# A change to a kernel

A Trainium2 kernel in raw Bass. Each change is traced through the code before it is run; then its result is given, and at the end why.

## The reference

~~~python
import numpy as np
import jax
import jax.numpy as jnp
def _softmax(x, axis=-1):
    return jax.nn.softmax(x, axis=axis)
def _gelu(x):
    return jax.nn.gelu(x, approximate=True)
def _silu(x):
    return jax.nn.silu(x)
def _sigmoid(x):
    return jax.nn.sigmoid(x)
def _layernorm(x, axis=-1, eps=1e-05):
    m = jnp.mean(x, axis=axis, keepdims=True)
    v = jnp.var(x, axis=axis, keepdims=True)
    return (x - m) / jnp.sqrt(v + eps)
def _scatter_add(tgt, idx, src, axis=0):
    return tgt.at[idx].add(src)
def _segment_sum(src, seg, n):
    return jax.ops.segment_sum(src, seg, n)
kernel_name = 'mk_prb_d1_jaxref_r2_d10c29'
def setup_inputs(seed: int=0):
    np.random.seed(seed)
    _w = jnp.asarray
    def _L0_attn_setup():
        import jax, jax.numpy as jnp
        import numpy as np
        B, S, D, H = (4, 1024, 512, 16)
        HD = D // H
        key = jax.random.key(seed)
        ks = jax.random.split(key, 5)
        s = 1.0 / np.sqrt(D)
        return {'x': jax.random.normal(ks[0], (B, S, D), dtype=jnp.float32), 'W_attn': jax.random.normal(ks[1], (D, 3 * D), dtype=jnp.float32) * s, 'b_attn': jnp.zeros((3 * D,), dtype=jnp.float32), 'W_proj': jax.random.normal(ks[2], (D, D), dtype=jnp.float32) * s, 'b_proj': jnp.zeros((D,), dtype=jnp.float32)}
    _L0_attn_in = _L0_attn_setup()
    def _L0_ffn_setup():
        import jax, jax.numpy as jnp
        import numpy as np
        BLOCK = 16
        _GRID = jnp.array([0.0, 0.5, 1.0, 1.5, 2.0, 3.0, 4.0, 6.0], dtype=jnp.float32)
        _MID = jnp.array([0.25, 0.75, 1.25, 1.75, 2.5, 3.5, 5.0], dtype=jnp.float32)
        def fp4_quant_dequant(x):
            shape = x.shape
            xb = x.reshape(shape[:-1] + (shape[-1] // BLOCK, BLOCK))
            scale = jnp.max(jnp.abs(xb), axis=-1, keepdims=True) / 6.0
            scale = jnp.maximum(scale, jnp.float32(1e-12))
            xn = xb / scale
            idx = jnp.searchsorted(_MID, jnp.abs(xn))
            q = _GRID[idx] * jnp.sign(xn) * scale
            return q.reshape(shape)
        def fp4_linear(x, w):
            xq = fp4_quant_dequant(x)
            wq = fp4_quant_dequant(w)
            return jnp.einsum('bsk,nk->bsn', xq, wq)
        key = jax.random.key(seed)
        k1, k2, k3, k4 = jax.random.split(key, 4)
        H, I = (512, 1408)
        x = jax.random.normal(k1, (4, 2048, H), dtype=jnp.float32)
        w_gate = jax.random.normal(k2, (I, H), dtype=jnp.float32) * 0.02
        w_up = jax.random.normal(k3, (I, H), dtype=jnp.float32) * 0.02
        w_down = jax.random.normal(k4, (H, I), dtype=jnp.float32) * 0.02
        return {'x': x, 'w_gate': w_gate, 'w_up': w_up, 'w_down': w_down}
    _L0_ffn_in = _L0_ffn_setup()
    _d = {'L0_attn_x': _L0_attn_in['x'], 'L0_attn_W_attn': _L0_attn_in['W_attn'], 'L0_attn_b_attn': _L0_attn_in['b_attn'], 'L0_attn_W_proj': _L0_attn_in['W_proj'], 'L0_attn_b_proj': _L0_attn_in['b_proj'], 'L0_ffn_w_gate': _L0_ffn_in['w_gate'], 'L0_ffn_w_up': _L0_ffn_in['w_up'], 'L0_ffn_w_down': _L0_ffn_in['w_down']}
    _x0 = _d['L0_attn_x']
    _d['L0_attn_x'] = jax.random.normal(jax.random.fold_in(jax.random.key(seed), 1), (8, 1024, 512), dtype=_x0.dtype)
    del _x0
    return _d
def reference(L0_attn_x, L0_attn_W_attn, L0_attn_b_attn, L0_attn_W_proj, L0_attn_b_proj, L0_ffn_w_gate, L0_ffn_w_up, L0_ffn_w_down):
    def _L0_attn_ref(x, W_attn, b_attn, W_proj, b_proj):
        import jax, jax.numpy as jnp
        import numpy as np
        B, S, D, H = (4, 1024, 512, 16)
        HD = D // H
        Bx, Sx, Dx = x.shape
        qkv = x @ W_attn + b_attn
        q, k, v = jnp.split(qkv, 3, axis=-1)
        q = q.reshape(Bx, Sx, H, HD).transpose(0, 2, 1, 3)
        k = k.reshape(Bx, Sx, H, HD).transpose(0, 2, 1, 3)
        v = v.reshape(Bx, Sx, H, HD).transpose(0, 2, 1, 3)
        att = jnp.einsum('bhqd,bhkd->bhqk', q, k) * HD ** (-0.5)
        causal = jnp.tril(jnp.ones((Sx, Sx), dtype=bool))
        att = jnp.where(causal[None, None], att, -jnp.inf)
        att = jax.nn.softmax(att, axis=-1)
        y = jnp.einsum('bhqk,bhkd->bhqd', att, v)
        y = y.transpose(0, 2, 1, 3).reshape(Bx, Sx, Dx)
        return y @ W_proj + b_proj
    def _L0_ffn_ref(x, w_gate, w_up, w_down):
        import jax, jax.numpy as jnp
        import numpy as np
        BLOCK = 16
        _GRID = jnp.array([0.0, 0.5, 1.0, 1.5, 2.0, 3.0, 4.0, 6.0], dtype=jnp.float32)
        _MID = jnp.array([0.25, 0.75, 1.25, 1.75, 2.5, 3.5, 5.0], dtype=jnp.float32)
        def fp4_quant_dequant(x):
            shape = x.shape
            xb = x.reshape(shape[:-1] + (shape[-1] // BLOCK, BLOCK))
            scale = jnp.max(jnp.abs(xb), axis=-1, keepdims=True) / 6.0
            scale = jnp.maximum(scale, jnp.float32(1e-12))
            xn = xb / scale
            idx = jnp.searchsorted(_MID, jnp.abs(xn))
            q = _GRID[idx] * jnp.sign(xn) * scale
            return q.reshape(shape)
        def fp4_linear(x, w):
            xq = fp4_quant_dequant(x)
            wq = fp4_quant_dequant(w)
            return jnp.einsum('bsk,nk->bsn', xq, wq)
        gate = fp4_linear(x, w_gate)
        y = fp4_linear(x, w_up)
        h = jax.nn.silu(gate) * y
        return fp4_linear(h, w_down)
    x = L0_attn_x
    xn = _layernorm(x, axis=-1)
    x = x + _L0_attn_ref(xn, L0_attn_W_attn, L0_attn_b_attn, L0_attn_W_proj, L0_attn_b_proj) + _L0_ffn_ref(xn, L0_ffn_w_gate, L0_ffn_w_up, L0_ffn_w_down)
    return x
_drawn_inputs = setup_inputs
def setup_inputs(seed=0):
    import zlib
    import numpy as np
    out = dict(_drawn_inputs(seed))
    spreads = {'L0_attn_b_attn': (0.0, 0.1), 'L0_attn_b_proj': (0.0, 0.1)}
    factors = {}
    for name, (base, spread) in spreads.items():
        noise = np.random.default_rng([zlib.crc32(name.encode()), seed]).standard_normal(out[name].shape)
        drawn = base * np.exp(spread * noise) if base else spread * noise
        out[name] = jnp.asarray(drawn.astype(out[name].dtype))
    for name, factor in factors.items():
        out[name] = (out[name] * factor).astype(out[name].dtype)
    return out
~~~

## The kernel

This version passes the check below. Parts that the changes do not touch are left out, as marked.

~~~python
from contextlib import ExitStack
import concourse.bass as bass
from concourse import mybir
P = 128
ALU = mybir.AluOpType
ACT = mybir.ActivationFunctionType
AX = mybir.AxisListType
F32 = mybir.dt.float32
F32R = mybir.dt.float32r
BF16 = mybir.dt.bfloat16
HEADS = 16
EPS = 1e-5
# ... lines 13 to 17 left out
class Memory:
    def __init__(self, nc):
        self.nc, self.top, self.start = nc, -(-nc.sbuf_base // 32) * 32, {}
    def after(self, name, shape, dt=F32):
        self.start[name] = self.top
        size = 4 if dt in (F32, F32R) else 2
        for n in shape[1:]:
            size *= n
        self.top += -(-size // 32) * 32
        return self.nc.alloc_sbuf_tensor_at(name, shape, dt, offset=self.start[name])
    def over(self, name, shape, dt, below, skip=0):
        return self.nc.alloc_sbuf_tensor_at(name, shape, dt, offset=self.start[below] + skip)
# ... lines 30 to 36 stand in the diff
    ST = S // P
    HG = P // HD
    G = HEADS // HG
    PAIRS = HEADS // 2
    HP = 2 * HD
    QC = 512
    NQ = S // QC
    PER = QC // P
    NQK = 2 * G * NQ
# ... lines 46 to 50 left out
    NPARTS = sum(len(parts) for parts in PARTS)
    PART0 = [sum(len(parts) for parts in PARTS[:kt]) for kt in range(ST + 1)]
# ... lines 53 to 55 left out
    for kt in range(RINGED - 1):
        PT0[kt] = 2 * P * sum(ST - k for k in range(kt))
    PT0[RINGED - 1] = PT0[1]
    PT_COLS = 2 * P * sum(ST - k for k in range(RINGED - 1))
    TAIL0 = {kt: 2 * P * sum(ST - k for k in range(RINGED, kt)) for kt in range(RINGED, ST)}
    TAIL = 2 * P * sum(ST - k for k in range(RINGED, ST))
# ... lines 62 to 65 left out
    SUMS = sum(summed(p) for p in range(PAIRS))
    TILES = 2 * ST
    TILE = [(h, q) for h in range(2) for t in range(ST // 2) for q in (ST // 2 + t, ST // 2 - 1 - t)]
    SHARE = [2, 3, 3, 2, 2, 2, 2, 0]
    M_UNIT = 2
    EARLY = TILES - sum(SHARE[:M_UNIT + 1])
    DEN_UNIT = 1
    Y_UNIT = ST - 1
    def beside(p, u):
        first = TILES + EARLY + p * TILES + sum(SHARE[:u])
        return [divmod(n, TILES) for n in range(first, first + SHARE[u]) if n < PAIRS * TILES]
    AHEAD = 2 * NQ
    QK = [(g, r, c) for c in range(NQ) for g in range(AHEAD // 2) for r in range(2)]
# ... lines 79 to 85 stand in the diff
    DN = {use: i for i, use in enumerate(DENSE)}
    ND = len(DENSE)
    assert NQ == 2 and XR == PER and AHEAD == ST - XR and len(QK) == NQK and len(PROJ) == NQK + ST + ST - XR
    assert ND % 2 == 0 and (PAIRS * NPARTS) % ST_RING == 0
    F = w_gate.shape[0]
# ... lines 91 to 97 stand in the diff
        return ctx.enter_context(nc.semaphore(name))
    norm_stats = sb("norm_stats", [P, B * ST, 2])
    wa = sb("wa", [P, 2, KC, 3 * D], F32R)
    stack01 = sb("stack01", [P, 2, 4, S], F32R)
    arena = sb("arena", [P, 2, KC, S], F32R)
    stage = sb("stage", [P, 2, 2, QC])
    v = sb("v", [P, ST, D])
# ... lines 105 to 107 left out
    xs = sb("xs", [P, XR, D])
    yt = sb("yt", [P, G, S])
    wp = sb("wp", [P, KC, D])
    bqk = sb("bqk", [P, 2 * G])
    bvc = sb("bvc", [P, KC])
    bp = sb("bp", [P, D])
# ... lines 114 to 117 left out
    rob = sb("rob", [P, 4, D])
# ... lines 119 to 124 left out
    shared.xsc = sb("xsc", [P, 3, D // BLK])
# ... lines 126 to 163 left out
    den_copy = sem("a_den_copy")
    inv_in = sem("a_inv_in")
    last_inverted = sem("a_last_inverted")
    y_div = sem("a_y_div")
    res_in = [sem(f"a_res_in{i}") for i in range(2)]
# ... lines 169 to 175 stand in the diff
    q_full, q_hi, q_lo = sem("a_q_full"), sem("a_q_hi"), sem("a_q_lo")
    q_out = [sem(f"a_q_out{i}") for i in range(2)]
    wgu_in = sem("a_wgu_in")
    wd_in = sem("a_wd_in")
    ONE = 1
    LOOPED = [*x_in, bn_part, bn_tile, var_eps, rstd, normed, kept, d_full, t_full, t_hi, t_lo, qk_hi, qk_lo, *qk_out,
              v_done, *stack_in, s_full, s_max, m_full, m_hi, m_lo, m_in, st_full, st_exp, pv_done, summed_up, den_full,
              den_copy, den_in, inverted, last_inverted, inv_out, inv_in, y_div, *res_in, o_res, o_sum, *o_out,
# ... lines 184 to 190 stand in the diff
        s = p % SLOTS
        return stack01[:, s] if s < 2 else arena[:, s - 2]
    def bank(kind, i):
        return ps_dense[:, DN[kind, i] % 2]
# ... lines 195 to 197 left out
    def v_head(t, p, h):
        first = (2 * p + h) * HD
        return v[:, t, first:first + HD]
# ... lines 201 to 212 left out
    def y_rows(h, s):
        first = (h + 2 * s) * HD
        return slice(first, first + HD)
# ... lines 216 to 222 left out
        return ps_dense[:, 1] if p % 2 == 0 else ps_y[:, :]
    def den_bank(p):
        return ps_dense[:, 0] if p < PAIRS - 1 else ps_s[:, 0:QC]
    NDEN = PAIRS - 1
# ... lines 227 to 239 stand in the diff
        eng.wait_ge(d_full, ONE + b * ND + DN[kind, i] + 1)
    def x_bank(t):
        return ps_st[:, t % ST_RING]
    HALVES = [(use, half) for use in PROJ for half in (0, 1)][-3 - TILES:-3]
    FIRST = {half: n for n, half in enumerate(HALVES)}
    NEEDS = {("QK", i): (c + 1) * PER for i, (_, _, c) in enumerate(QK)}
    NEEDS.update({("V", t): t + 1 for t in range(ST)})
    def batches(eng, body):
# ... lines 248 to 253 stand in the diff
                sp.wait_ge(w_lo, k - 1)
            sp.dma_start(w_stage(k), w_attn[k * P:(k + 1) * P, :]).then_inc(w_load[k % 2], DMA)
        rows = w_proj.rearrange("(k p) n -> p k n", p=P)
        sp.dma_start(wp[:, :, :], rows).then_inc(b_load, DMA)
        sp.dma_start(bqk[:, :], b_attn[0:2 * D].rearrange("(g p) -> p g", p=P),
                     allow_slow_non_contiguous=True).then_inc(b_load, DMA)
        sp.dma_start(bvc[:, :], b_attn[2 * D:3 * D].rearrange("(g p) -> p g", p=P),
                     allow_slow_non_contiguous=True).then_inc(b_load, DMA)
        sp.dma_start(bp[:, :], b_proj.unsqueeze(0).to_broadcast([P, D])).then_inc(b_load, DMA)
# ... lines 263 to 265 left out
        sp.dma_start(ones_scratch.rearrange("o (t n) -> (o t) n", n=HD), ones[0:2 * S // HD, :]).then_inc(ones_out, DMA)
        sp.wait_ge(ones_out, DMA)
        def load_x(b, t):
            sp.wait_ge(t_hi, ONE + b * ST + max(t - XR + 1, 0))
# ... lines 270 to 286 stand in the diff
            def stack_loads(p):
                g, o = p * 2 // HG, p * 2 % HG * HD
                loads = [(stack(p)[j * HD:(j + 1) * HD, 2 * r:2 * r + 2],
                          qk_scratch[r, part, g, o:o + HP].rearrange("(h d) n -> d h n", h=2))
                         for r, parts in ((0, (0, 1, 0)), (1, (0, 0, 1))) for j, part in enumerate(parts)]
                loads.append((stack(p)[KS:KM, 2:4], ones_scratch.unsqueeze(1).to_broadcast([2, 2, S])))
# ... lines 293 to 300 left out
            loaded = sp.snap(ONE + b * (PAIRS // SLOTS) * LOADS * DMA)
            for s in range(SLOTS):
                sp.wait_ge(stack_in[s], loaded)
            waiting = stack_loads(0) + stack_loads(1)
            for i, (g, r, c) in enumerate(QK):
# ... lines 306 to 312 stand in the diff
                for _ in range(LOADS_AFTER.get(i, 0)):
                    load(*waiting.pop(0))
                if i == 6:
                    store_unit(0)
                    if final:
# ... lines 318 to 324 stand in the diff
            later = stack_loads(2) + stack_loads(3)
            sp.wait_ge(v_done, ONE + b * ST + ST)
            load(*later.pop(LOADS - 1))
            sent = sp.snap(ONE + b * (NQK // 2) * DMA + (NQK // 2) * DMA)
# ... lines 329 to 332 left out
            def den_rows(p):
                sp.wait_ge(den_copy, ONE + b * NDEN + p + 1)
                for r in range(2 * 2):
                    rows = QC // den.shape[1]
                    sp.dma_start(den[r * rows:(r + 1) * rows, :],
                                 dn[r * HD:r * HD + 1].rearrange("o (a k) -> o a k", k=den.shape[1])).then_inc(den_in, DMA)
            def spread(p):
                sp.wait_ge(inverted, ONE + b * NDEN + p + 1)
                sp.dma_start(inv_scratch.rearrange("h (a k) -> (h a) k", k=den.shape[1]), inv[:, :]).then_inc(inv_out, DMA)
                sp.wait_ge(inv_out, ONE + b * NDEN * DMA + (p + 1) * DMA)
                for r in range(2 * 2):
                    sp.dma_start(ob[r * HD:(r + 1) * HD, 0],
                                 inv_scratch[r // 2, r % 2 * QC:(r % 2 + 1) * QC].unsqueeze(0).to_broadcast([HD, QC]))\
                      .then_inc(inv_in, DMA)
            for p in range(PAIRS):
# ... lines 348 to 353 left out
                if p == PAIRS - 3:
                    if final:
                        shared.load_first(sp)
# ... lines 357 to 359 left out
                if p + SLOTS < PAIRS:
                    sp.wait_ge(st_exp, ONE + b * PAIRS * NPARTS + (p + 1) * NPARTS)
                    for args in stack_loads(p + SLOTS):
                        load(*args)
# ... lines 364 to 370 stand in the diff
        pool.memset(causal[:, :], 0.0)
        pool.memset(mx[:, :], 0.0).then_inc(zeroed, 1)
        pool.memset(eps[:, :], EPS)
        pool.memset(mhalf[:, :], -0.5)
# ... lines 375 to 390 left out
        def body(b, final):
            for t in range(XR, ST):
                inv_std(b, t)
            def x_and_bias(t):
                pool.wait_ge(res_in[t % 2], ONE + b * (ST // 2) * DMA + (t // 2 + 1) * DMA)
                nc.gpsimd.tensor_tensor(res[:, t % 2], res[:, t % 2], bp[:, :], ALU.add).then_inc(o_res, 1)
            def sum_up(p, kt):
                pool.wait_ge(st_exp, ONE + b * PAIRS * NPARTS + p * NPARTS + PART0[kt + 1])
                if kt > 1:
                    pool.wait_ge(summed_up, ONE + b * SUMS + p * RINGED + kt)
                both = stage[:, :, :, :].rearrange("p h a n -> p h (a n)")
                cols = slice(kt * P, S)
                if kt == 0:
                    nc.gpsimd.tensor_tensor(both[:, :, 0:P], exps(0)[:, :, 0:P], ones[:, 0:1].unsqueeze(2).to_broadcast([P, 2, P]),
                                            ALU.mult).then_inc(summed_up, 1)
                elif kt == 1:
                    nc.gpsimd.tensor_tensor(both[:, :, cols], exps(0)[:, :, cols], exps(1), ALU.add).then_inc(summed_up, 1)
                else:
                    nc.gpsimd.tensor_tensor(both[:, :, cols], both[:, :, cols], exps(kt), ALU.add).then_inc(summed_up, 1)
            for i in range(2):
                pool.wait_ge(qk_out[i], ONE + b * (NQK // 2) * DMA + (NQK // 2) * DMA)
            for p in range(PAIRS):
                if p == PAIRS - 1 and not final:
                    inv_std(b + 1, 0, XR)
                if p:
                    pool.wait_ge(den_full, ONE + b * PAIRS + p)
                for kt in SUM_ORDER[:summed(p)]:
                    sum_up(p, kt)
            pool.wait_ge(bias_sum, 1)
            for t in range(ST):
                x_and_bias(t)
        batches(pool, body)
    def vector(dve):
        for k in range(KC):
# ... lines 425 to 428 left out
        for k in range(KC):
# ... lines 430 to 442 left out
        def low_of_x(b, t):
            dve.wait_ge(t_hi, ONE + b * ST + t + 1)
            cols = slice(t * P, (t + 1) * P)
            nc.vector.tensor_tensor(arena[:, 1, :, cols], x_bank(t).rearrange("p (k n) -> p k n", k=KC),
# ... lines 447 to 455 left out
        def body(b, final):
# ... lines 457 to 482 left out
            def divide(p):
# ... lines 484 to 488 left out
                first = p % 2 * HP
                for s in range(2):
                    rows = slice(s * HP, (s + 1) * HP)
                    nc.vector.tensor_tensor(by_tile(yt[first:first + HP, p // 2])[:, s::2], by_tile(y_bank(p)[rows]),
# ... lines 493 to 500 left out
                nc.vector.tensor_tensor(ob[:, k % 2], bank("P", k), res[:, k % 2], ALU.add).then_inc(o_sum, 1)
            def low_of_qk(i):
                g, r, c = QK[i]
                dve.wait_ge(qk_hi, ONE + b * NQK + i + 1)
                nc.vector.scalar_tensor_tensor(out=stage[:, i % 2, 1].bitcast(F32R), in0=bank("QK", i),
# ... lines 506 to 508 left out
            def v_of(t):
                filled(dve, b, "V", t)
                nc.vector.tensor_copy(v[:, t], bank("V", t)).then_inc(v_done, 1)
            def link(n, step, ins):
                ins.then_inc(q_chain, 1)
                dve.wait_ge(q_chain, ONE + n * LINKS + step)
            def wide(a):
                return a.unsqueeze(2).to_broadcast([P, NB, BLK])
# ... lines 517 to 523 stand in the diff
                link(n, 2, nc.vector.tensor_scalar(sc[:, 1], sc[:, 0], 1.0 / 6.0, MIN_SCALE, ALU.mult, ALU.max))
                link(n, 3, nc.vector.reciprocal(sc[:, 2], sc[:, 1]))
# ... lines 526 to 532 stand in the diff
                nc.vector.scalar_tensor_tensor(out=d, in0=a, scalar=1.5 * ROUND, in1=d, op0=ALU.max,
                                               op1=ALU.subtract).then_inc(q_d, 1)
# ... lines 535 to 541 stand in the diff
                                        ALU.subtract).then_inc(q_lo, 1)
            def keep():
                dve.wait_ge(rstd, ONE + b * ST + ST)
                nc.vector.tensor_copy(norm_stats[:, bass.ds(b * ST, ST), :], mv[:, :, :]).then_inc(kept, 1)
            aside = {("QK", 0): [(stats, b, 4)], ("QK", 1): [(norm, b, 4), (stats, b, 5)],
                     ("QK", 2): [(norm, b, 5), (stats, b, 6)], ("QK", 3): [(norm, b, 6), (stats, b, 7)],
                     ("V", 0): [(norm, b, 7), (keep,)]}
            for use in PROJ:
                kind, i = use
                if (use, 0) in FIRST:
                    row_max(0, FIRST[use, 0])
                if (use, 1) in FIRST:
                    row_max(0, FIRST[use, 1])
                {"T": lambda t: low_of_x(b, t), "QK": low_of_qk, "V": v_of}[kind](i)
                for step, *args in aside.get(use, []):
                    step(*args)
                if use == ("V", 2):
                    scale_unit(0)
                if use == ("QK", 4):
                    round_unit(0)
                if use == ("QK", 5):
# ... lines 563 to 578 stand in the diff
            for n in range(EARLY):
                row_max(1, n)
            for p in range(PAIRS):
                for u in range(ST):
                    tiles = beside(p, u)
# ... lines 584 to 595 left out
                    if p == PAIRS - 1 and u == M_UNIT:
                        if final:
                            shared.quantise_first(dve)
# ... lines 599 to 609 left out
            else:
                shared.low_of_first(dve)
# ... lines 612 to 626 left out
        batches(dve, body)
    def scalar(act):
        for k in range(KC):
            act.wait_ge(w_load[k % 2], (k // 2 + 1) * DMA)
            nc.scalar.activation(wa[:, 0, k], w_stage(k), ACT.Copy).then_inc(w_hi, 1)
        act.wait_ge(w_lo, KC)
        act.wait_ge(b_load, 4 * DMA)
        def high_of_x(b, t):
            act.wait_ge(t_full, ONE + b * ST + t + 1)
            nc.scalar.activation(arena[:, 0, :, t * P:(t + 1) * P],
# ... lines 637 to 673 stand in the diff
                if kind != "QK":
                    continue
                g, r, _ = QK[i]
                act.wait_ge(qk_out[i % 2], ONE + b * (NQK // 2) * DMA + (i // 2) * DMA)
                filled(act, b, "QK", i)
                nc.scalar.activation(stage[:, i % 2, 0].bitcast(F32R), bank("QK", i), ACT.Identity,
                                     bias=bqk[:, r * G + g:r * G + g + 1]).then_inc(qk_hi, 1)
            def load(k):
                t = OUT[k]
                act.wait_ge(o_sum, ONE + b * ST + max(k - 1, 0))
                act.dma_start(res[:, k % 2], x[b, t * P:(t + 1) * P, :]).then_inc(res_in[k % 2], DMA)
            for i in range(2):
                act.wait_ge(q_out[i], ONE + (slot_turns(b, 2 + i) + (i == 0 and final)) * 2 * DMA)
# ... lines 687 to 698 stand in the diff
                    if kt == RINGED - 1:
                        act.wait_ge(pv_done, ONE + b * PAIRS * ST + p * ST + 2)
                        act.wait_ge(summed_up, ONE + b * SUMS + p * RINGED + FREED[1])
                    elif kt < RINGED and p:
# ... lines 703 to 716 left out
            act.wait_ge(den_full, ONE + b * PAIRS + PAIRS)
            for k in range(2):
                load(k)
            if not final:
# ... lines 721 to 730 stand in the diff
                act.wait_ge(o_sum, ONE + b * ST + k + 1)
                act.dma_start(acc[b, t * P:(t + 1) * P, :], ob[:, k % 2]).then_inc(o_out[k % 2], DMA)
                if k + 2 < ST:
                    load(k + 2)
                if k == 0:
                    magnitudes(one)
                if k == 2:
                    magnitudes(two)
                if k == 3:
                    high_of_unit(one)
                if k == 5:
                    high_of_unit(two)
# ... lines 743 to 749 stand in the diff
        pe.wait_ge(consts, 2)
        for k in range(KC):
            pe.wait_ge(bias_cols, k + 1)
            last = nc.tensor.matmul(ps_y[:, :], yt[:, k, 0:P], wp[:, k, :], start=k == 0, stop=k == KC - 1)
        last.then_inc(bias_full, 1)
        def transpose_x(b, t):
            pe.wait_ge(t_lo, ONE + b * ST + max(t - ST_RING + 1, 0))
            pe.wait_ge(normed, ONE + b * ST + t + 1)
            for k in range(KC):
# ... lines 759 to 763 left out
        def body(b, final):
            def emptied(kind, i):
                n = DN[kind, i] - 2
# ... lines 767 to 770 left out
                s, per = {"QK": (qk_lo, NQK), "V": (v_done, ST), "P": (o_sum, ST)}[k]
                pe.wait_ge(s, ONE + b * per + j + 1)
            def split_product(use, left, right):
                terms = [(k, lh, rh) for k in range(KC) for lh, rh in ((0, 0), (0, 1), (1, 0))]
                for n, (k, lh, rh) in enumerate(terms):
                    if n == len(terms) // 2 and (use, 0) in FIRST:
                        scores(0, FIRST[use, 0])
                        mask_scores(0, FIRST[use, 0])
                    last = nc.tensor.matmul(bank(*use), left(lh, k), right(rh, k), start=n == 0, stop=n == len(terms) - 1)
                last.then_inc(d_full, 1)
                if (use, 1) in FIRST:
                    scores(0, FIRST[use, 1])
                    mask_scores(0, FIRST[use, 1])
            def scores(p, n):
# ... lines 785 to 787 left out
                if n == 0:
                    pe.wait_ge(stack_in[p % SLOTS], ONE + b * (PAIRS // SLOTS) * LOADS * DMA
                               + (p // SLOTS + 1) * LOADS * DMA)
                if (n == 0 and p == 1) or (n == 1 and p > 1):
                    pe.wait_ge(m_lo, ONE + b * PAIRS + p)
                if p > 1 and n == EARLY + sum(SHARE[:DEN_UNIT]) + 1:
# ... lines 794 to 802 left out
                h, q = TILE[n]
                nc.tensor.matmul(scores_bank(p, n)[:, q * P:(q + 1) * P], identb[:, :], causal[:, :], start=False,
                                 stop=True).then_inc(s_full, 1)
            def maxima(p):
# ... lines 807 to 813 stand in the diff
                    last = nc.tensor.transpose(ps_y[:, k * P:(k + 1) * P], unit_space[i % 2][:, 1, k * P:(k + 1) * P],
                                               ident[:, :])
                last.then_inc(q_full, 1)
            def transposed_scores(p, kt, i):
# ... lines 818 to 840 left out
            def denominators(p):
                pe.wait_ge(summed_up, ONE + b * SUMS + p * RINGED + summed(p))
                if p + 2 < PAIRS:
                    pe.wait_ge(s_max, ONE + b * PAIRS * TILES + (p + 2) * TILES + EARLY + sum(SHARE[:DEN_UNIT]))
# ... lines 845 to 857 left out
            for use in PROJ:
                kind, i = use
                if kind == "T":
                    transpose_x(b, i)
                    continue
                emptied(*use)
                if NEEDS[use] > split:
                    split = NEEDS[use]
                    pe.wait_ge(t_lo, ONE + b * ST + split)
                if kind == "QK":
                    g, r, c = QK[i]
                    split_product(use, lambda l, k: wa[:, l, k, r * D + g * P:r * D + (g + 1) * P],
                                  lambda l, k: arena[:, l, k, c * QC:(c + 1) * QC])
                else:
                    split_product(use, lambda l, k: arena[:, l, k, i * P:(i + 1) * P],
# ... lines 873 to 881 stand in the diff
            pe.wait_ge(v_done, ONE + b * ST + ST)
            for n in range(EARLY):
                scores(1, n)
                mask_scores(1, n)
# ... lines 886 to 926 left out
            else:
                shared.transpose_first(pe)
# ... lines 929 to 931 left out
                    last = nc.tensor.matmul(bank("P", k), yt[:, g, t * P:(t + 1) * P], wp[:, g, :],
                                            start=g == 0, stop=g == G - 1)
# ... lines 934 to 954 left out
        batches(pe, body)
    def all_quantised(eng):
        for i in range(2):
            eng.wait_ge(q_out[i], ONE + (UNITS + 1 - i) // 2 * 2 * DMA)
    def all_added(eng):
        for i in range(2):
            eng.wait_ge(o_out[i], ONE + B * (ST // 2) * DMA)
    def projected(eng):
        eng.wait_ge(o_sum, ONE + B * ST)
    def x_read(eng):
        eng.wait_ge(t_lo, ONE + B * ST)
    shared.norm_stats, shared.ident = norm_stats, ident
    shared.wgu_in, shared.wd_in = wgu_in, wd_in
    shared.all_quantised, shared.all_added, shared.projected, shared.x_read = all_quantised, all_added, projected, x_read
    return sync, gpsimd, vector, scalar, tensor
def feed_forward(nc, ctx, memory, shared, x, F, acc, wq, out):
    N, D = x.shape
    KC, FC = D // P, F // P
    NT = N // P
    CH = [(f, min(512, F - f)) for f in range(0, F, 512)]
    TR = [(f, min(8, FC - f)) for f in range(0, FC, 8)]
    assert len(CH) == 3 and len(TR) == 2
    X_AT = FC * 3 * 2 // 3
    DMA = 16
    def sem(name):
        return ctx.enter_context(nc.semaphore(name))
    over = memory.over
    wgu = over("wgu", [P, 2, 2 * FC, D], F32R, "wa")
    wd = over("wd", [P, 2, FC, D], F32R, "arena", 2 * 2 * FC * D * 4 - 2 * KC * 3 * D * 4 - 2 * 4 * 2 * D * 4)
    xqt = over("xqt", [P, 2, KC, P], F32R, "v", 3 * D * 2 * 4)
    xt = over("xt", [P, D], F32, "xs")
    xq = over("xq", [P, D], F32, "xs", D * 4)
    xa = over("xa", [P, D], F32, "xs", 2 * D * 4)
    xd = over("xd", [P, D], F32, "xs", 3 * D * 4)
# ... lines 989 to 993 left out
    hqt = over("hqt", [P, 2, FC, P], F32R, "yt")
    at = over("at", [P, D], F32, "yt", 2 * FC * P * 4)
    ot = over("ot", [P, D], F32, "yt", 2 * FC * P * 4 + D * 4)
    silu = over("silu", [P, 3, 512], F32, "wp")
    ident, norm_stats, xsc = shared.ident, shared.norm_stats, shared.xsc
    shared.wd = wd
    ps = ctx.enter_context(nc.psum_tensor("f_ps", [P, 3, 2, 512], F32))
    ps_o = ctx.enter_context(nc.psum_tensor("f_ps_o", [P, D], F32))
# ... lines 1002 to 1015 left out
    def wide(a):
        return a.unsqueeze(2).to_broadcast([P, a.shape[1], BLK])
    LINKS = 5
    def quantise(chain, base, src, t, d, a, sc, scaled, absed, abs_value, done, free=lambda: None,
# ... lines 1020 to 1031 left out
        aside()
        nc.vector.wait_ge(absed, abs_value)
        link(nc.vector.scalar_tensor_tensor(out=d, in0=a, scalar=1.5 * ROUND, in1=t, op0=ALU.max, op1=ALU.add))
        nc.vector.scalar_tensor_tensor(out=d, in0=a, scalar=1.5 * ROUND, in1=d, op0=ALU.max,
                                       op1=ALU.subtract).then_inc(done[0], 1)
# ... lines 1037 to 1050 stand in the diff
            sp.dma_start(xt[:, :], x[bass.ds(t * P, P), :]).then_inc(x_in, DMA)
        def load_acc(t):
            sp.dma_start(at[:, :], acc[bass.ds(t * P, P), :]).then_inc(a_in, DMA)
        def store(t):
            sp.wait_ge(o_add, t + 1)
# ... lines 1056 to 1062 stand in the diff
        load_acc(0)
        for t in range(2, 4):
            sp.wait_ge(x_t, t)
            load_x(t)
        with sp.Fori(4, NT) as t:
# ... lines 1068 to 1076 left out
    def load_first(sp):
        shared.x_read(sp)
        sp.dma_start(xt[:, :], x[0:P, :]).then_inc(x_in, DMA)
    shared.load_first = load_first
    def quantise_x(dve, t):
# ... lines 1082 to 1084 left out
        nc.vector.tensor_scalar(xd[:, :], xt[:, :], norm_stats[:, bass.ds(t, 1), 0], norm_stats[:, bass.ds(t, 1), 1],
# ... lines 1086 to 1089 left out
    def low_of_x(dve, t):
        dve.wait_ge(xt_hi, t + 1)
        nc.vector.tensor_tensor(xqt[:, 1], ps[:, 2, 0].rearrange("p (k n) -> p k n", k=KC),
                                xqt[:, 0].bitcast(F32), ALU.subtract).then_inc(xt_lo, 1)
    def vector(dve):
# ... lines 1095 to 1115 left out
        def step(t, first=False, second=False, last=False):
            if not first:
# ... lines 1118 to 1120 left out
            if not first and not second:
                add(t - 2)
            if not first:
# ... lines 1124 to 1130 left out
        shared.all_quantised(dve)
        step(0, first=True)
        step(1, second=True)
        with dve.Fori(2, NT - 1) as t:
# ... lines 1135 to 1141 left out
    shared.quantise_first = lambda dve: quantise_x(dve, 0)
    shared.low_of_first = lambda dve: low_of_x(dve, 0)
# ... lines 1144 to 1146 left out
    def high_of_x(act, t):
        act.wait_ge(xt_full, t + 1)
        nc.scalar.activation(xqt[:, 0], ps[:, 2, 0].rearrange("p (k n) -> p k n", k=KC), ACT.Copy).then_inc(xt_hi, 1)
    shared.abs_first = lambda act: abs_x(act, 0)
    shared.high_of_first = lambda act: high_of_x(act, 0)
    def scalar(act):
# ... lines 1153 to 1164 left out
        def step(t, first=False, last=False):
            if not first:
# ... lines 1167 to 1169 left out
            if not first:
# ... lines 1171 to 1177 left out
        step(0, first=True)
        with act.Fori(1, NT - 1) as t:
# ... lines 1180 to 1184 left out
    def transpose_x(pe, t):
        pe.wait_ge(x_q, t + 1)
        for k in range(KC):
            last = nc.tensor.transpose(ps[:, 2, 0, k * P:(k + 1) * P], xq[:, k * P:(k + 1) * P], ident[:, :])
        last.then_inc(xt_full, 1)
    shared.transpose_first = lambda pe: transpose_x(pe, 0)
    def tensor(pe):
# ... lines 1192 to 1197 left out
        def gate_up(t, c):
            f, n = CH[c]
            for gu in range(2):
                terms = [(k, a, b) for k in range(KC) for a, b in ((0, 0), (0, 1), (1, 0))]
                for i, (k, a, b) in enumerate(terms):
                    last = nc.tensor.matmul(ps[:, [0, 1, 1][c], gu, 0:n].rearrange("p (j n) -> p j n", n=P), xqt[:, a, k],
                                            wgu[:, b, gu * FC + f // P:gu * FC + (f + n) // P, k * P:(k + 1) * P],
                                            start=i == 0, stop=i == len(terms) - 1)
            last.then_inc(gu_full, 1)
        def down(t, next_x=False):
            terms = [(k, a, b) for k in range(FC) for a, b in ((0, 0), (0, 1), (1, 0))]
            for i, (k, a, b) in enumerate(terms):
                if next_x and i == X_AT:
                    transpose_x(pe, t + 2)
                last = nc.tensor.matmul(ps_o[:, :], hqt[:, a, k], wd[:, b, k], start=i == 0, stop=i == len(terms) - 1)
            last.then_inc(o_full, 1)
        def step(t, first=False, second=False, last=False):
            pe.wait_ge(xt_lo, t + 1)
# ... lines 1216 to 1222 stand in the diff
            gate_up(t, 1)
            if not first:
                pe.wait_ge(h_q, t)
                transpose_h(t - 1, 0)
# ... lines 1227 to 1230 left out
            if first:
                transpose_x(pe, t + 1)
            else:
                pe.wait_ge(ht_lo, t * 2)
                if second:
                    pe.wait_ge(shared.wd_in, DOWN_LOADS * DMA)
                    shared.projected(pe)
# ... lines 1238 to 1240 left out
        step(0, first=True)
        step(1, second=True)
        with pe.Fori(2, NT - 1) as t:
# ... lines 1244 to 1253 left out
def layer(nc, x, w_attn, b_attn, w_proj, b_proj, w_gate, w_up, w_down, out):
    B, S, D = x.shape
    groups = D // P
    with ExitStack() as ctx:
        qk_scratch = nc.dram_tensor("qk_scratch", (2, 2, groups, P, S), F32).ap()
# ... lines 1259 to 1271 stand in the diff
        def _(sp):
            attend[0](sp)
            feed[0](sp)
        @block.gpsimd
        def _(pool):
            attend[1](pool)
        @block.vector
        def _(dve):
# ... lines 1280 to 1282 left out
        def _(act):
# ... lines 1284 to 1286 left out
        def _(pe):
# ... lines 1288 to 1291 left out
def kernel(**inputs):
# ... lines 1293 to 1298 left out
    for name in _INS:
        a = _np.ascontiguousarray(inputs[name])
        arrays[f"in_{name}"] = a
        args.append(nc.dram_tensor(f"in_{name}", a.shape, _mybir.dt.from_np(a.dtype), kind="ExternalInput").ap())
    shape = tuple(inputs["L0_attn_x"].shape)
    args.append(nc.dram_tensor("out_0", shape, _mybir.dt.float32, kind="ExternalOutput").ap())
# ... lines 1305 to 1307 left out
~~~

## The check

Each version is built for the chip and then run in the instruction-level simulator with its race detector on. The run must end, and the outputs must be finite and agree with the reference within bounds. A version can fail by a data race, a semaphore race, a deadlock, NaN or inf, wrong values, a read of memory that it has not written, or a refusal by the build. The simulator fills memory that was never written with NaN and refuses most reads of bytes that still belong to an earlier tile.

## Change 1, to the kernel above

~~~diff
--- before.py
+++ after.py
@@ -30,7 +30,7 @@
 class Shared:
     pass
 def attention(nc, ctx, banks, memory, shared, x, w_attn, b_attn, w_proj, b_proj, w_gate, w_up, w_down, qk_scratch, ones_scratch,
-              inv_scratch, acc, raw, wq):
+              inv_scratch, acc, wq):
     B, S, D = x.shape
     HD = D // HEADS
     KC = D // P
@@ -79,7 +79,7 @@
     QK += [(g, r, c) for g in range(AHEAD // 2, G) for r in range(2) for c in range(NQ)]
     GROUP0 = max(i for i, (g, _, _) in enumerate(QK) if g == 0) + 1
     OUT = [*range(ST // 2, ST), *range(ST // 2)]
-    PROJ = """QK0 QK1 QK2 T4 QK3 T5 V0 T6 V1 T7 V2 QK4 QK5 V3 QK6 V4 QK7 V5
+    PROJ = """QK0 QK1 QK2 T4 QK3 T5 V0 T6 V1 T7 V2 QK4 QK5 V3 V4 V5 QK6 QK7
               QK8 QK9 QK10 QK11 QK12 QK13 QK14 QK15 V6 V7""".split()
     PROJ = [(use.rstrip("0123456789"), int(use.lstrip("TQKV"))) for use in PROJ]
     DENSE = [use for use in PROJ if use[0] != "T"] + [("P", k) for k in range(ST)]
@@ -91,7 +91,10 @@
     FC = F // P
     UNITS = 3 * FC
     PER_BATCH = 4
-    assert UNITS == B * PER_BATCH + 1 and D == KC * P and PER_BATCH == 4
+    GATE, UP, DOWN = range(3)
+    LEFT = [(UP, FC - 1), *((DOWN, u) for u in range(B - 1, FC))]
+    REST = [(0, FC - B + 1, GATE, B - 1), (FC - B + 1, B - 1, UP, 2 * (B - 1) - FC)]
+    assert UNITS == B * PER_BATCH + 1 and D == KC * P and PER_BATCH == 4 and len(LEFT) == PER_BATCH + 1
     NB = D // BLK
     sb = memory.after
     def sem(name):
@@ -169,7 +172,6 @@
     o_res = sem("a_o_res")
     o_sum = sem("a_o_sum")
     o_out = [sem(f"a_o_out{i}") for i in range(2)]
-    q_raw = sem("a_q_raw")
     q_in = [sem(f"a_q_in{i}") for i in range(2)]
     q_chain = sem("a_q_chain")
     q_t, q_abs, q_d, q_q = sem("a_q_t"), sem("a_q_abs"), sem("a_q_d"), sem("a_q_q")
@@ -184,7 +186,7 @@
               *q_in, q_chain, q_t, q_abs, q_d, q_q, q_full, q_hi, q_lo, *q_out]
     DMA = 16
     LOADS = 7
-    LOADS_AFTER = {6: 5, 7: 2, **{i: 1 for i in range(9, NQK)}}
+    LOADS_AFTER = {GROUP0 - 1: LOADS, **{i: 1 for i in range(9, NQK)}}
     def w_stage(k):
         return pt[:, (k % 2) * 3 * D:(k % 2 + 1) * 3 * D]
     def stack(p):
@@ -227,13 +229,20 @@
     unit_space = [pt[:, i * 5 * D:(i + 1) * 5 * D].rearrange("p (a n) -> p a n", a=5) for i in range(2)]
     unit_scales = [pt[:, 10 * D + i * 3 * NB:10 * D + (i + 1) * 3 * NB].rearrange("p (a n) -> p a n", a=3) for i in range(2)]
     LINKS = 5
-    def unit_of(b, final, i):
-        if not final:
-            return b * PER_BATCH + i, b * PER_BATCH + i
-        return b * PER_BATCH + i, [b * PER_BATCH, b * PER_BATCH + 1, UNITS - 1, b * PER_BATCH + 2, b * PER_BATCH + 3][i]
+    def turn(b, i):
+        return b * PER_BATCH + i
+    def unit_of(b, rest, i):
+        if rest is None:
+            return LEFT[i]
+        matrix, first = rest
+        return [(GATE, b), (UP, b), (DOWN, b), (matrix, b + first)][i]
+    def weights(matrix, u):
+        if matrix == DOWN:
+            return w_down.rearrange("(r p) f -> p r f", p=P)[:, :, bass.ds(u * P, P)]
+        return [w_gate, w_up][matrix][bass.ds(u * P, P), :]
     def slot_turns(b, i):
         return b * (PER_BATCH // 2) + i // 2
-    DOWN_READY = [(0, 0, UNITS - 3 - 2 * FC), (1, FC - 1, 1)]
+    DOWN_READY = FC - 2
     def beside_projection(final):
         return (3, 4) if final else (2, 3)
     def filled(eng, b, kind, i):
@@ -248,6 +257,11 @@
         with eng.Fori(0, B - 1) as b:
             body(b, False)
         body(B - 1, True)
+    def batches_and_rest(eng, body):
+        for first, end, matrix, unit in REST:
+            with eng.Fori(first, end) as b:
+                body(b, False, (matrix, unit - first))
+        body(B - 1, True, None)
     def sync(sp):
         for k in range(KC):
             if k >= 2:
@@ -270,17 +284,20 @@
             sp.dma_start(xs[:, t % XR], x[b, t * P:(t + 1) * P, :]).then_inc(x_in[t % XR], DMA)
         for t in range(XR):
             load_x(0, t)
-        def body(b, final):
+        def body(b, final, rest):
             for t in range(XR, ST):
                 load_x(b, t)
             def load_unit(i):
-                sp.dma_start(unit_space[i % 2][:, 0], raw[unit_of(b, final, i)[1]]).then_inc(q_in[i % 2], DMA)
+                matrix, u = unit_of(b, rest, i)
+                space = unit_space[i % 2][:, 0]
+                if matrix == DOWN:
+                    space = space.rearrange("p (r n) -> p r n", n=P)
+                sp.dma_start(space, weights(matrix, u)).then_inc(q_in[i % 2], DMA)
             def store_unit(i):
-                n, unit = unit_of(b, final, i)
-                sp.wait_ge(q_lo, ONE + n + 1)
+                matrix, u = unit_of(b, rest, i)
+                sp.wait_ge(q_lo, ONE + turn(b, i) + 1)
                 for half in range(2):
-                    sp.dma_start(wq[half, :, unit], unit_space[i % 2][:, 3 + half]).then_inc(q_out[i % 2], DMA)
-            sp.wait_ge(q_raw, 6 * DMA)
+                    sp.dma_start(wq[half, :, matrix * FC + u], unit_space[i % 2][:, 3 + half]).then_inc(q_out[i % 2], DMA)
             sp.wait_ge(q_lo, ONE + b * PER_BATCH)
             for i in range(2):
                 load_unit(i)
@@ -306,7 +323,7 @@
                 sp.wait_ge(qk_lo, ONE + b * NQK + i + 1)
                 sp.dma_start(qk_scratch[r, :, g, :, c * QC:(c + 1) * QC].rearrange("l p n -> p l n"),
                              stage[:, i % 2].bitcast(F32)).then_inc(qk_out[i % 2], DMA)
-                if i == GROUP0:
+                if i == GROUP0 - 1:
                     sent = sp.snap(ONE + b * (NQK // 2) * DMA + GROUP0 // 2 * DMA)
                     for h in range(2):
                         sp.wait_ge(qk_out[h], sent)
@@ -318,7 +335,7 @@
                         load_unit(2)
                 if i == 7:
                     store_unit(1)
-                if i == 9 and final:
+                if i == 11 and final:
                     store_unit(2)
             assert not waiting
             maxima(0)
@@ -364,7 +381,7 @@
             sp.wait_ge(den_full, ONE + b * PAIRS + PAIRS)
             for i in beside_projection(final):
                 load_unit(i)
-        batches(sp, body)
+        batches_and_rest(sp, body)
     def gpsimd(pool):
         pool.memset(ident[:, :], 0.0)
         pool.memset(identb[:, :], 0.0)
@@ -517,7 +534,7 @@
             def in_blocks(a):
                 return a.rearrange("p (n k) -> p n k", k=BLK)
             def scale_unit(i):
-                n, _ = unit_of(b, final, i)
+                n = turn(b, i)
                 w, t, sc = unit_space[i % 2][:, 0], unit_space[i % 2][:, 1], unit_scales[i % 2]
                 dve.wait_ge(q_in[i % 2], ONE + (slot_turns(b, i) + 1) * DMA)
                 link(n, 1, nc.vector.tensor_reduce(sc[:, 0], in_blocks(w), axis=AX.X, op=ALU.max, apply_absolute_value=True))
@@ -526,7 +543,7 @@
                 link(n, 4, nc.vector.tensor_scalar(sc[:, 2], sc[:, 2], TIE, None, ALU.mult))
                 nc.vector.tensor_tensor(in_blocks(t), in_blocks(w), wide(sc[:, 2]), ALU.mult).then_inc(q_t, 1)
             def round_unit(i):
-                n, _ = unit_of(b, final, i)
+                n = turn(b, i)
                 d, t, a, sc = *(unit_space[i % 2][:, k] for k in range(3)), unit_scales[i % 2]
                 dve.wait_ge(q_abs, ONE + n + 1)
                 link(n, 5, nc.vector.scalar_tensor_tensor(out=d, in0=a, scalar=1.5 * ROUND, in1=t, op0=ALU.max, op1=ALU.add))
@@ -535,7 +552,7 @@
                 dve.wait_ge(q_d, ONE + n + 1)
                 nc.vector.tensor_tensor(in_blocks(t), in_blocks(d), wide(sc[:, 1]), ALU.mult).then_inc(q_q, 1)
             def low_of_unit(i):
-                n, _ = unit_of(b, final, i)
+                n = turn(b, i)
                 dve.wait_ge(q_out[i % 2], ONE + slot_turns(b, i) * 2 * DMA)
                 dve.wait_ge(q_hi, ONE + n + 1)
                 nc.vector.tensor_tensor(unit_space[i % 2][:, 4].bitcast(F32R), ps_y[:, :], unit_space[i % 2][:, 3],
@@ -563,16 +580,16 @@
                     scale_unit(1)
                 if use == ("V", 3):
                     round_unit(1)
-                if use == ("QK", 6):
+                if use == ("V", 4):
                     low_of_unit(0)
-                if use == ("QK", 7):
+                if use == ("V", 5):
                     low_of_unit(1)
                 if final:
-                    if use == ("V", 4):
+                    if use == ("QK", 7):
                         scale_unit(2)
-                    if use == ("V", 5):
+                    if use == ("QK", 8):
                         round_unit(2)
-                    if use == ("QK", 9):
+                    if use == ("QK", 10):
                         low_of_unit(2)
                 if use == PROJ[-2]:
                     split_max(0)
@@ -637,37 +654,31 @@
                                  x_bank(t).rearrange("p (k n) -> p k n", k=KC), ACT.Copy).then_inc(t_hi, 1)
         for t in range(XR):
             high_of_x(0, t)
-        act.dma_start(raw[0:FC].rearrange("u p n -> (u p) n"), w_gate).then_inc(q_raw, DMA)
-        act.dma_start(raw[FC:2 * FC].rearrange("u p n -> (u p) n"), w_up).then_inc(q_raw, DMA)
-        for r in range(KC):
-            act.dma_start(raw[2 * FC:UNITS, :, r * P:(r + 1) * P],
-                          w_down[r * P:(r + 1) * P].rearrange("p (u n) -> u p n", n=P)).then_inc(q_raw, DMA)
-        def body(b, final):
+        def body(b, final, rest):
             def magnitudes(i):
-                n, _ = unit_of(b, final, i)
+                n = turn(b, i)
                 act.wait_ge(q_t, ONE + n + 1)
                 nc.scalar.activation(unit_space[i % 2][:, 2], unit_space[i % 2][:, 1], ACT.Abs, scale=ROUND).then_inc(q_abs, 1)
             def high_of_unit(i):
-                n, _ = unit_of(b, final, i)
+                n = turn(b, i)
                 act.wait_ge(q_out[i % 2], ONE + slot_turns(b, i) * 2 * DMA)
                 act.wait_ge(q_full, ONE + n + 1)
                 nc.scalar.activation(unit_space[i % 2][:, 3].bitcast(F32R), ps_y[:, :], ACT.Copy).then_inc(q_hi, 1)
             def store_unit(i):
-                n, unit = unit_of(b, final, i)
-                act.wait_ge(q_lo, ONE + n + 1)
+                matrix, u = unit_of(b, rest, i)
+                act.wait_ge(q_lo, ONE + turn(b, i) + 1)
                 for half in range(2):
-                    act.dma_start(wq[half, :, unit], unit_space[i % 2][:, 3 + half]).then_inc(q_out[i % 2], DMA)
+                    act.dma_start(wq[half, :, matrix * FC + u], unit_space[i % 2][:, 3 + half]).then_inc(q_out[i % 2], DMA)
             for kind, i in PROJ:
                 if (kind, i) == ("QK", 4):
                     magnitudes(0)
                 if (kind, i) == ("QK", 6):
                     magnitudes(1)
                     high_of_unit(0)
-                if (kind, i) == ("QK", 7):
                     high_of_unit(1)
-                    if final:
-                        magnitudes(2)
-                if (kind, i) == ("QK", 9) and final:
+                if (kind, i) == ("QK", 8) and final:
+                    magnitudes(2)
+                if (kind, i) == ("QK", 10) and final:
                     high_of_unit(2)
                 if kind == "T":
                     high_of_x(b, i)
@@ -687,12 +698,9 @@
             if final:
                 act.wait_ge(v_done, ONE + b * ST + ST)
                 act.wait_ge(qk_lo, ONE + b * NQK + NQK)
-                shared.load_gate_up(act, 0)
             for p in range(PAIRS):
-                if final and p == PAIRS - 2:
-                    shared.load_gate_up(act, 1)
-                if final and p == PAIRS - 1:
-                    shared.load_gate_up(act, 2)
+                if final:
+                    shared.load_gate_up(act, p)
                 for kt in range(ST):
                     if final and p == PAIRS - 1 and kt == RINGED:
                         shared.abs_first(act)
@@ -721,10 +729,9 @@
                 for t in range(XR):
                     high_of_x(b + 1, t)
             else:
-                for n, first, units in DOWN_READY:
-                    for half in range(2):
-                        act.dma_start(shared.wd[:, half, first:first + units].bitcast(F32),
-                                      wq[half, :, 2 * FC + first:2 * FC + first + units]).then_inc(wd_in, DMA)
+                for half in range(2):
+                    act.dma_start(shared.wd[:, half, 0:DOWN_READY].bitcast(F32),
+                                  wq[half, :, 2 * FC:2 * FC + DOWN_READY]).then_inc(wd_in, DMA)
                 shared.high_of_first(act)
             one, two = beside_projection(final)
             for k, t in enumerate(OUT):
@@ -743,7 +750,7 @@
                 if k == 6:
                     store_unit(one)
             store_unit(two)
-        batches(act, body)
+        batches_and_rest(act, body)
     def tensor(pe):
         pe.wait_ge(w_lo, KC)
         pe.wait_ge(b_load, 4 * DMA)
@@ -807,7 +814,7 @@
                 pe.wait_ge(s_max, ONE + b * PAIRS * TILES + (p + 1) * TILES)
                 nc.tensor.transpose(maxima_bank(p), mx[:, :], ident[:, :]).then_inc(m_full, 1)
             def transpose_unit(i):
-                n, _ = unit_of(b, final, i)
+                n = turn(b, i)
                 pe.wait_ge(q_lo, ONE + n)
                 pe.wait_ge(q_q, ONE + n + 1)
                 for k in range(KC):
@@ -873,9 +880,9 @@
                                   lambda l, k: wa[:, l, k, 2 * D:3 * D])
                 if use == ("V", 3):
                     transpose_unit(0)
-                if use == ("V", 4):
+                if use == ("V", 5):
                     transpose_unit(1)
-                if use == ("QK", 8) and final:
+                if use == ("QK", 9) and final:
                     transpose_unit(2)
                 if use == PROJ[-2]:
                     maxima(0)
@@ -1037,14 +1044,13 @@
         nc.vector.wait_ge(done[0], done[1])
         nc.vector.tensor_tensor(blocks(t), blocks(d), wide(sc[:, 1]), ALU.mult).then_inc(done[2], 1)
     x_d, h_d = sem("f_x_d"), sem("f_h_d")
-    PIECES = [[(0, 0, 2 * FC), (1, 0, 2)], [(1, 2, 16)], [(1, 18, 4)]]
-    GATE_UP_LOADS = sum(len(piece) for piece in PIECES)
-    DOWN_LOADS = 6
+    PIECES = [(0, 0, 5), (0, 5, 5), (0, 10, 5), (0, 15, 7), (1, 0, 2), (1, 2, 8), (1, 10, 8), (1, 18, 4)]
+    DOWN_LOADS = 4
     assert 2 * FC == 22 and FC == 11
-    def load_gate_up(act, n):
-        for half, first, units in PIECES[n]:
-            act.dma_start(wgu[:, half, first:first + units].bitcast(F32),
-                          wq[half, :, first:first + units]).then_inc(shared.wgu_in, DMA)
+    def load_gate_up(act, p):
+        half, first, units = PIECES[p]
+        act.dma_start(wgu[:, half, first:first + units].bitcast(F32),
+                      wq[half, :, first:first + units]).then_inc(shared.wgu_in, DMA)
     shared.load_gate_up = load_gate_up
     def sync(sp):
         def load_x(t):
@@ -1056,7 +1062,7 @@
             sp.dma_start(out[bass.ds(t * P, P), :], ot[:, :]).then_inc(o_out, DMA)
         shared.all_quantised(sp)
         for half in range(2):
-            sp.dma_start(wd[:, half, FC - 3:FC - 1].bitcast(F32), wq[half, :, 3 * FC - 3:3 * FC - 1]).then_inc(shared.wd_in, DMA)
+            sp.dma_start(wd[:, half, FC - 2:FC].bitcast(F32), wq[half, :, 3 * FC - 2:3 * FC]).then_inc(shared.wd_in, DMA)
         sp.wait_ge(x_t, 1)
         load_x(1)
         shared.all_added(sp)
@@ -1216,7 +1222,7 @@
             if not first:
                 pe.wait_ge(ht_lo, t * 2 - 2)
             if first:
-                pe.wait_ge(shared.wgu_in, GATE_UP_LOADS * DMA)
+                pe.wait_ge(shared.wgu_in, len(PIECES) * DMA)
             gate_up(t, 0)
             if not first:
                 pe.wait_ge(h_mul, t * 3)
@@ -1259,13 +1265,12 @@
         ones_scratch = nc.dram_tensor("ones_scratch", (2, S), F32).ap()
         inv_scratch = nc.dram_tensor("inv_scratch", (2, S), F32).ap()
         acc = nc.dram_tensor("acc_scratch", (B, S, D), F32).ap()
-        raw = nc.dram_tensor("raw_scratch", (3 * (w_gate.shape[0] // P), P, D), F32).ap()
         wq = nc.dram_tensor("wq_scratch", (2, P, 3 * (w_gate.shape[0] // P), D), F32).ap()
         flat = "b s d -> (b s) d"
         memory, shared = Memory(nc), Shared()
         with ExitStack() as banks:
             attend = attention(nc, ctx, banks, memory, shared, x, w_attn, b_attn, w_proj, b_proj, w_gate, w_up, w_down,
-                               qk_scratch, ones_scratch, inv_scratch, acc, raw, wq)
+                               qk_scratch, ones_scratch, inv_scratch, acc, wq)
         feed = feed_forward(nc, ctx, memory, shared, x.rearrange(flat), w_gate.shape[0], acc.rearrange(flat), wq, out.rearrange(flat))
         block = ctx.enter_context(nc.Block())
         @block.sync
~~~

### Trace

1. Hunks in order.
- `attention` loses `raw`.
- `PROJ` moves V4, V5 ahead of QK6, QK7.
- `LEFT` and `REST` are new.
- `q_raw` goes.
- `LOADS_AFTER` becomes {5: 7, 9..15: 1}.
- `turn` and `weights` are new, `unit_of` is rewritten; `DOWN_READY` becomes 9.
- `batches_and_rest` is added for sp and act.
- sp loads units straight from the weights, and stores to `matrix * FC + u`. The `GROUP0` wait is one turn earlier; `store_unit(2)` runs at i == 11.
- DVE, ACT and PE move their unit steps to other uses.
- `load_gate_up` runs once per pair, with eight `PIECES`.
- `wd` loads cover 0:9 on act and 9:11 on sp; `DOWN_LOADS` is 4.
- `raw` is dropped in `layer`.

2. Constants: x is (8, 1024, 512), so B=8, S=1024, D=512, HD=32, ST=8, G=4, PAIRS=8, NQK=16. F=1408 gives FC=11 and UNITS=33 = 8*4+1, so the assert holds. `LEFT` = UP 10 and DOWN 7, 8, 9, 10, which is five entries, also as asserted.

3. Stack loads: is group 0 complete when its loads go out? The first eight QK entries have g = 0,0,1,1,0,0,1,1, so GROUP0 = 6. At i == 5 the store of QK5 has been issued, and `sent` adds `GROUP0 // 2 * DMA` = 48 per semaphore. Parity 0 has stores 0, 2, 4 and parity 1 has 1, 3, 5, so 48 each means all six landed. Then 7 loads follow, and 7 more at i = 9..15, making 14 = two pairs. `assert not waiting` holds.

4. Order of the unit steps in the new `PROJ`: can they deadlock? DVE does scale 0 after V2, round 0 after QK4, scale 1 after QK5, round 1 after V3, low 0 after V4, low 1 after V5. PE transposes unit 0 after V3 and unit 1 after V5. ACT, before QK6, does magnitudes 1, high 0, high 1. Round 1 needs magnitudes 1, which needs scale 1 (after QK5). High 0 needs the transpose after V3. Low 0 needs high 0. Transpose 1 waits `q_lo >= ONE + n` with n = 1, given by low 0. High 1 then runs, and low 1 after it. The chain has no cycle.

5. The final batch's third unit: sp loads it at i == 6 after `store_unit(0)`. DVE scales after QK7, ACT takes magnitudes before QK8, DVE rounds after QK8, PE transposes after QK9, ACT takes the high part before QK10, DVE the low part after QK10, and sp stores after QK11. Each step waits only on an earlier one. The scores woven into the projection start at half 37 of 56 (QK8, second half), later than the stack loads after QK5.

6. Is the overlay of `wgu` safe with one piece per pair? `wa` is 49152 bytes and each `wgu` half is 22*2048 = 45056. Pieces 0 to 4 end at 45056 + 4096 = 49152, inside `wa`, behind the waits on `v_done` and `qk_lo`. Piece 5 covers 49152..65536, stack slot 0, last used by pair 4. Piece 6 is slot 1 (pair 5). Piece 7 covers 81920..90112, the start of slot 2 (pair 6). ACT reaches pair p after its exponentials of pair p-1, which consume PE's transposed scores. The exact `st_full` wait is left out, but the old schedule relied on the same pair distance for slots 1 and 2.

7. `wgu_in` receives 8 DMAs and PE waits `len(PIECES) * DMA` = 128. `wd_in` gets 2 from act and 2 from sp, and `DOWN_LOADS` = 4 agrees. Act's 0:9 reads DOWN 0..8; DOWN 7 and 8 are final units 1 and 2. The waits before are `slot_turns(7, 2) + 1` = 16 turns on slot 0 and 15 on slot 1, which cover both. DOWN 9 and 10 wait for `all_quantised`.

8. Direct loads: for DOWN, `"(r p) f -> p r f"` sliced at `u * P` gives element [p, r, n] = w_down[r*128+p, u*128+n], the layout that the raw copy had. The destination is `p (r n)` viewed in three dims, partition first. Both sides keep a contiguous last dim of 128.

9. Do the units cover all 33 slots? `REST` evaluates to (0, 4, GATE, 7) and (4, 7, UP, 2*7-11 = 3). `batches_and_rest` passes `(matrix, unit - first)`, and `unit_of` returns `(matrix, b + first)`. First loop: 7-0 = 7, so b = 0..3 gives GATE 7, 8, 9, 10. Second loop: 3-4 = -1, so b = 4, 5, 6 gives UP 3, 4, 5.

10. The rest of the table: batches 0..6 give GATE 0..6, UP 0..6, DOWN 0..6. The final batch gives UP 10 and DOWN 7..10. GATE is complete and DOWN is complete. UP has 0..6 with 3, 4, 5 twice, plus 10. UP 7, 8, 9 are quantised by nobody. The value 3 would be right as an offset (4+3 = 7), but the code subtracts `first` from it.

11. Could the double writes race first? UP 3 is written by sp at b=3, i=1 and by act at b=4, i=3. Both are slot 1, and `high_of_unit(3)` on act waits `q_out[1]` for all earlier turns before the later store. The full increment means that the earlier data landed, so the writes are ordered and carry equal values.

12. Who reads the missing slots? `wq[half, :, 11+7 .. 11+9]` is units 18, 19, 20. `PIECES[3]` = (0, 15, 7) reads units 15..21 of half 0 at p = 3 of the final batch, and `PIECES[7]` = (1, 18, 4) reads 18..21 of half 1. `wq` is a fresh DRAM scratch tensor whose only writers are the two `store_unit` functions. These bytes were never written and hold NaN. Were the read let through, `gate_up` would multiply them and NaN would reach `h` and the output.

13. Weighing: the schedule, the counts and the overlays close as far as the printed lines go. The coverage of UP does not: three blocks are read without ever being written, on every schedule. The first event is the DMA at p = 3 of the last batch reading unwritten DRAM; NaN downstream is its consequence and the next most likely form of the report. The forecast is a failure by a read of never-written memory.

Verdict before the run: it reads memory that it has not written, or goes out of bounds (chance of passing: 3 in 100).

### Result

The version produced NaN or inf.

~~~text
NonfiniteError: wq_scratch has 196608 nan elements, 42.857142857142854%
~~~

## Trying a fix

Steps 9, 10 and 12 found this fault. The 196608 NaN elements are 3 units of 128 * 512, UP 7 to 9; 42.857142857142854% is 3/7 of the seven-unit `PIECES[3]` read of `wq_scratch`. The second `REST` row needs its first unit, `B - 1`.

~~~diff
--- before.py
+++ after.py
@@ -94,5 +94,5 @@
     GATE, UP, DOWN = range(3)
     LEFT = [(UP, FC - 1), *((DOWN, u) for u in range(B - 1, FC))]
-    REST = [(0, FC - B + 1, GATE, B - 1), (FC - B + 1, B - 1, UP, 2 * (B - 1) - FC)]
+    REST = [(0, FC - B + 1, GATE, B - 1), (FC - B + 1, B - 1, UP, B - 1)]
     assert UNITS == B * PER_BATCH + 1 and D == KC * P and PER_BATCH == 4 and len(LEFT) == PER_BATCH + 1
     NB = D // BLK
~~~

With `unit - first` equal to 7 - 4 = 3, batches 4, 5 and 6 quantise UP 7, 8 and 9, so all 33 units are written once. No count, turn or space changes. The risk is what the stop at pair 3 hid: `PIECES` 5 to 7 over the stack slots, the `wd` loads and the feed-forward. Their printed ranges and semaphore totals agree, which weighs towards a pass. Chance of passing: 88 in 100.

The patched version passed the check.

The run confirms that the batches now fill the blocks that `load_gate_up` reads, and that pieces 4 to 7, the `wd` loads and the feed-forward pass the check; the patched version was not run on a chip. The patch cures the fault by one start value. It gives up no overlap and no part of the change. The first `REST` row was already right. By the printed code, taking `- first` out of `batches_and_rest` and keeping the 3 should mend it too, since the first row starts at batch 0 and 4 + 3 = 7; that was not run.

## Why change 1 failed

The rule comes from the code: every unit of `wq` needs a store before a load, in `load_gate_up` or into `wd`, reads it. The last field of a `REST` row is the first unit that its loop makes, since `batches_and_rest` subtracts `first` and `unit_of` adds b back.

Before the change the unit number was linear, `b * PER_BATCH + i`, with `UNITS - 1` put into the last batch's list, so that no unit was skipped or made twice.

A chip would be harmed too, by the code: three blocks of up weights would be whatever DRAM held.

The trace in hindsight. The forecast before the first run was right about the cause. The run reports it as NaN, in `wq_scratch` itself and not downstream, so the checker flagged the contents at the read. Steps 9 and 10 decided the case, and step 12 named the reading DMA. Step 6 rested partly on the left-out `st_full` wait and on the old schedule's pair distance. The failing run stopped before it could test pieces 4 to 7 or the `wd` loads; the patched version keeps those orderings and passes, so the check found no second fault behind the first.

To carry over. When a linear block number is replaced by a table of (matrix, block) pairs with start offsets, list every block that the loops produce and compare it with what the readers load. A count assert such as `UNITS == B * PER_BATCH + 1` does not catch duplicates that hide gaps.
